# A change to a kernel

A Trainium2 kernel in Tile for eight cores. Each change is traced through the code before it is run; then its result is given, and at the end why.

## The inputs

From the reference program:

~~~python
kernel_name = 'mk_rec_standalone_d1_rec_c916c6'
_drawn_inputs = setup_float32
def setup_float32(seed: int = 0):
    np.random.seed(seed)
    _w = jnp.asarray
    def _rec_inputs():
        import jax
        import jax.numpy as jnp
        _rk = jax.random.key(0)
        r_embedded_features = -0.000611745 + 1.00059 * jax.random.normal(jax.random.fold_in(_rk, 1), (1024, 39, 16), jnp.float32)
        return r_embedded_features
    r_embedded_features = _rec_inputs()
    def _L0_rec_setup():
        import jax, jax.numpy as jnp
        import numpy as np
        B, F0, D = (4096, 39, 16)
        CIN = [128, 128, 128]
        def _cin_layer(X0, Xi, W, b):
            H = W.shape[0]
            F0_, Fi = (X0.shape[1], Xi.shape[1])
            Wr = W.reshape(H, F0_, Fi)
            return jnp.einsum('hjk,bjd,bkd->bhd', Wr, X0, Xi) + b[None, :, None]
        key = jax.random.key(0)
        ks = jax.random.split(key, 4)
        x = jax.random.normal(ks[0], (B, F0, D), dtype=jnp.float32)
        fields = [F0] + CIN
        inp = {'embedded_features': x}
        for i in range(len(CIN)):
            cin = F0 * fields[i]
            cout = fields[i + 1]
            kw = jax.random.fold_in(ks[1], i)
            inp[f'W{i}'] = jax.random.normal(kw, (cout, cin), dtype=jnp.float32) / np.sqrt(cin)
            inp[f'b{i}'] = jnp.zeros((cout,), dtype=jnp.float32)
        return inp
    _L0_rec_all = _L0_rec_setup()
    _L0_rec_in = {k: v for k, v in _L0_rec_all.items() if k in ('W0', 'b0', 'W1', 'b1', 'W2', 'b2', )}
    del _L0_rec_all
    return {
        "r_embedded_features": r_embedded_features,
        "L0_rec_W0": _L0_rec_in["W0"],
        "L0_rec_b0": _L0_rec_in["b0"],
        "L0_rec_W1": _L0_rec_in["W1"],
        "L0_rec_b1": _L0_rec_in["b1"],
        "L0_rec_W2": _L0_rec_in["W2"],
        "L0_rec_b2": _L0_rec_in["b2"],
    }
def setup_float32(seed=0):
    import zlib
    import numpy as np
    out = dict(_drawn_inputs(seed))
    spreads = {'L0_rec_b0': (0.0, 0.1), 'L0_rec_b1': (0.0, 0.1), 'L0_rec_b2': (0.0, 0.1)}
    factors = {}
    for name, (base, spread) in spreads.items():
        noise = np.random.default_rng([zlib.crc32(name.encode()), seed]).standard_normal(out[name].shape)
        drawn = base * np.exp(spread * noise) if base else spread * noise
        out[name] = jnp.asarray(drawn.astype(out[name].dtype))
    for name, factor in factors.items():
        out[name] = (out[name] * factor).astype(out[name].dtype)
    return out
def setup_inputs():
    return {k: jnp.asarray(v).astype(jnp.bfloat16) for k, v in setup_float32(0).items()}
~~~

## The kernel

This version passes the check below.

~~~python
from contextlib import ExitStack
import concourse.bass as bass
from concourse import mybir
from concourse.masks import make_identity
BF = mybir.dt.bfloat16
F32 = mybir.dt.float32
ACTF = mybir.ActivationFunctionType
MULT = mybir.AluOpType.mult
ADD = mybir.AluOpType.add
ET = mybir.EngineType
AXX = mybir.AxisListType.X
F = 39
D = 16
H = 128
P = 128
NB = [16, 32, 32, 32, 16]
NC = len(NB)
B0 = [sum(NB[:c]) for c in range(NC)]
BL = B0[-1]
XR = 59
def input_shard_spec():
    return {"r_embedded_features": (("core_a", "core_b", "hbm"), None, None)}
def view(ap, dims, off=0, parts=None, p0=0):
    p = ap.ap[0]
    return bass.AP(ap.tensor, ap.offset + p0 * p[0] + off, [[p[0], parts or p[1]]] + [list(x) for x in dims])
def kernel(tc, ins, outs):
    nc = tc.nc
    x0 = ins["r_embedded_features"]
    w0, w1, w2 = (ins["L0_rec_W%d" % i] for i in range(3))
    b0, b1, b2 = (ins["L0_rec_b%d" % i] for i in range(3))
    out = outs[0]
    with (
        tc.tile_pool(name="const", bufs=1) as cst,
        tc.tile_pool(name="zp", bufs=3) as zp,
        tc.tile_pool(name="bp", bufs=2) as bp,
        tc.tile_pool(name="ps", bufs=2, space=bass.MemoryType.PSUM) as ps,
        tc.tile_pool(name="ps1", bufs=1, space=bass.MemoryType.PSUM) as ps1,
        tc.tile_pool(name="dr", bufs=1, space=bass.MemoryType.DRAM) as dr,
        ExitStack() as ms,
    ):
        ms.enter_context(tc.manual_schedule(engines={ET.PE, ET.DVE, ET.Activation, ET.SP}))
        def ctile(shape, dt, name):
            return cst.tile(shape, dt, name=name)
        xn = ctile([P, XR, D], BF, "xn")
        wb = ctile([P, 58, F], BF, "wb")
        w1n = ctile([P, F * H], BF, "w1n")
        w2n = ctile([P, F * H], BF, "w2n")
        bb = ctile([P, 3], BF, "bb")
        b2r = ctile([1, H], BF, "b2r")
        w0v = w0[:, :].rearrange("h (j k) -> h j k", j=F)
        def load_w1(a, b):
            nc.sync.dma_start(out=w1n[:, a * H:b * H], in_=w1[:, a * H:b * H])
        nc.sync.dma_start(out=xn[:, 0:F, :], in_=x0[:, :, :])
        nc.scalar.dma_start(out=xn[:, F:XR, :], in_=x0[:, 0:XR - F, :])
        nc.sync.dma_start(out=wb[:, 0:F, :], in_=w0v)
        nc.scalar.dma_start(out=wb[:, F:58, :], in_=w0v[:, 0:58 - F, :])
        ident = ctile([P, P], BF, "ident")
        make_identity(nc, ident[:])
        for i, b in enumerate((b0, b1, b2)):
            nc.gpsimd.dma_start(out=bb[:, i:i + 1], in_=b[:].unsqueeze(1))
        nc.gpsimd.dma_start(out=b2r[:], in_=b2[:].unsqueeze(0))
        load_w1(36, 39)
        load_w1(0, 12)
        load_w1(12, 24)
        sel = ctile([XR, 8, 3, F], BF, "sel")
        nc.vector.tensor_copy(out=sel[:, 7, :, :], in_=view(ident[:], [[0, 3], [1, F]], 0, parts=XR))
        nc.vector.tensor_copy(out=sel[:, 0:7, :, :], in_=view(ident[:], [[3, 7], [1, 3], [1, F]], 0, parts=XR))
        rsel = ctile([P, 4, 4, 32], BF, "rsel")
        for r in range(4):
            nc.vector.tensor_copy(out=rsel[:, r, :, :], in_=view(ident[:], [[0, 4], [4, 32]], r))
        mask = ctile([P, 8], F32, "mask")
        nc.vector.tensor_reduce(out=mask[:], in_=ident[:].rearrange("p (b d) -> p b d", d=D), axis=AXX, op=ADD)
        xq = ctile([P, 16, 40], BF, "xq")
        nc.vector.memset(xq[:, :, 39:40], 1.0)
        ones = ctile([1, P], BF, "ones")
        nc.vector.memset(ones[:], 16.0)
        xt = ctile([XR, 2048], BF, "xt")
        xs = dr.tile([XR, 2048], BF, name="xs")
        tps = []
        for half in range(2):
            tp = ps.tile([XR, 8, P], BF, name="tp", tag="t")
            for d in range(8):
                nc.tensor.transpose(tp[:, d, :], xn[:, :, half * 8 + d], ident[:])
            tps.append(tp)
        def xt_evac(eng, half, ba, bb_):
            dst = xt[:, ba * D:bb_ * D].rearrange("p (b d) -> p d b", d=D)[:, half * 8:half * 8 + 8, :]
            src = tps[half][:, :, ba:bb_]
            if eng == 0:
                nc.scalar.copy(out=dst, in_=src)
            else:
                nc.vector.tensor_copy(out=dst, in_=src)
        e0 = NB[0]
        xt_evac(0, 0, 0, e0)
        xt_evac(0, 1, 0, e0)
        nc.sync.dma_start(out=xs[:, 0:e0 * D], in_=xt[:, 0:e0 * D])
        wa = ctile([P, F, 58], BF, "wa")
        nc.vector.tensor_copy(out=wa[:, :, 0:F], in_=wb[:, 0:F, :])
        nc.vector.tensor_copy(out=wa[:, :, F:58], in_=wb[:, 0:F, 0:58 - F])
        nc.vector.memset(view(wb[:], [[F + 1, F]]), 0.0)
        ws = ctile([P, 7, 3, F], BF, "ws")
        w0t = ctile([117, 7, H], BF, "w0t")
        def w0_add(a, b):
            ns = 3 if b < 7 else 2
            nc.vector.tensor_tensor(out=ws[:, a:b, 0:ns, :], in0=view(wa[:], [[3, b - a], [1, ns], [59, F]], 3 * a),
                                    in1=view(wb[:], [[3 * F, b - a], [F, ns], [F + 1, F]], 3 * F * a), op=ADD)
        def w0_tr(a, b):
            tpw = ps1.tile([117, 4, H], BF, name="tpw", tag="res")
            m = 117 if b < 7 else 78
            for t in range(a, b):
                nc.tensor.transpose(tpw[0:m, t - a, :], view(ws[:], [[1, m]], t * 117), ident[:])
            nc.scalar.copy(out=w0t[0:m, a:b, :], in_=tpw[0:m, 0:b - a, :])
        bf = ctile([P, 3], F32, "bf")
        w0_add(0, 4)
        w0_add(4, 6)
        w0_add(6, 7)
        nc.vector.tensor_copy(out=bf[:], in_=bb[:])
        b2x = ctile([P, 1], F32, "b2x")
        nc.vector.tensor_scalar_mul(out=b2x[:], in0=bf[:, 2:3], scalar1=16.0)
        ar = ctile([117, 2048], BF, "ar")
        xsv = xs[:, :]
        XW = xsv.ap[0][0]
        def xsrc(dims, off):
            return bass.AP(xsv.tensor, xsv.offset + off, [list(x) for x in dims])
        def load_bt(c):
            n, o = NB[c] * D, B0[c] * D
            bt = bp.tile([117, 7, n], BF, name="bt", tag="bt")
            for s in range(3):
                nt = 7 if s < 2 else 6
                nc.sync.dma_start(out=bt[s * F:(s + 1) * F, 0:nt, :], in_=xsrc([[XW, F], [3 * XW, nt], [1, n]], o + s * XW))
            return bt
        def load_xr_nat(c):
            n, o = NB[c] * D, B0[c] * D
            xr = bp.tile([P, 12, n], BF, name="xr", tag="xr")
            nc.sync.dma_start(out=xr[:, 9:12, :], in_=xsrc([[0, 128], [XW, 3], [1, n]], o + 36 * XW))
            return xr
        def load_xr(c, xr, ga, gb, eng=None):
            n, o = NB[c] * D, B0[c] * D
            for j in range(4):
                (eng or nc.sync).dma_start(out=xr[32 * j:32 * j + 32, ga:gb, :],
                                           in_=xsrc([[0, 32], [4 * XW, gb - ga], [1, n]], o + (4 * ga + j) * XW))
        w1t = ctile([P, F, H], BF, "w1t")
        w2t = ctile([P, F, H], BF, "w2t")
        def prep_w(dst, i0, srcs):
            for q in range(0, len(srcs), 8):
                n = min(8, len(srcs) - q)
                tpw = ps.tile([P, 8, H], BF, name="tpw2", tag="t")
                for i in range(n):
                    nc.tensor.transpose(tpw[:, i, :], srcs[q + i], ident[:])
                nc.scalar.copy(out=dst[:, i0 + q:i0 + q + n, :], in_=tpw[:, 0:n, :])
        def w1g(g):
            return [view(w1n[:], [[4, 128]], 4 * g * H + r) for r in range(4)]
        x1 = ctile([P, 2048], BF, "x1")
        def l1_mm(acc, z, m, a, b):
            for t in range(a, b):
                nc.tensor.matmul(acc[:], lhsT=w0t[0:m, t, :], rhs=z[0:m, t - a, :], start=(t == 0), stop=(t == 6))
        def l1_first():
            c, n, o = 0, NB[0] * D, 0
            acc = ps1.tile([P, n], F32, name="acc1", tag="acc1")
            sp = []
            ap_ = ps.tile([117, n], F32, name="selp", tag="g")
            nc.tensor.matmul(ap_[:], lhsT=view(sel[:], [[1, 117]], 7 * 117), rhs=xt[:, 0:n], start=True, stop=True)
            nc.scalar.copy(out=ar[:, 0:n], in_=ap_[:])
            for q in range(4):
                a, b = 2 * q, min(2 * q + 2, 7)
                m = 117 if b < 7 else 78
                bq = ps.tile([117, 2, n], F32, name="selp", tag=("acc2", "g")[q % 2])
                for t in range(a, b):
                    nc.tensor.matmul(bq[0:m, t - a, :], lhsT=view(sel[:], [[1, m]], t * 117), rhs=xt[:, 0:n],
                                     start=True, stop=True)
                z = ctile([117, 2, n], BF, "z0%d" % q)
                nc.vector.tensor_tensor(out=z[0:m, 0:b - a, :], in0=bq[0:m, 0:b - a, :],
                                        in1=view(ar[:], [[0, b - a], [1, n]], 0, parts=m), op=MULT)
                sp.append((z, m, a, b))
            xt_evac(1, 0, e0, P)
            w0_tr(0, 4)
            xt_evac(0, 1, e0, P)
            prep_w(w1t, 36, [view(w1n[:], [[1, 128]], j * H) for j in (36, 37, 38)])
            w0_tr(4, 6)
            w0_tr(6, 7)
            prep_w(w1t, 0, w1g(0) + w1g(1))
            for z, m, a, b in sp:
                l1_mm(acc, z, m, a, b)
            nc.scalar.activation(out=x1[:, 0:n], in_=acc[:], func=ACTF.Identity, bias=bf[:, 0:1])
            xk = bp.tile([P, 4, n], BF, name="xk", tag="xk")
            for h in range(2):
                rp = ps.tile([P, 2, n], F32, name="rp", tag="g")
                for r in range(2):
                    nc.tensor.matmul(rp[:, r, :], lhsT=view(rsel[:], [[1, 128]], (2 * h + r) * 128), rhs=x1[:, 0:n],
                                     start=True, stop=True)
                nc.scalar.copy(out=xk[:, 2 * h:2 * h + 2, :], in_=rp[:])
            return xk
        def layer1(c, bt):
            n, o = NB[c] * D, B0[c] * D
            acc = ps1.tile([P, n], F32, name="acc1", tag="acc1")
            for a, b in ((0, 6), (6, 7)):
                m = 117 if b < 7 else 78
                z = zp.tile([P, b - a, n], BF, name="z", tag="z")
                nc.vector.tensor_tensor(out=z[0:m, :, :], in0=bt[0:m, a:b, :],
                                        in1=view(ar[:], [[0, b - a], [1, n]], o, parts=m), op=MULT)
                l1_mm(acc, z, m, a, b)
            nc.scalar.activation(out=x1[:, o:o + n], in_=acc[:], func=ACTF.Identity, bias=bf[:, 0:1])
            xd = dr.tile([P, n], BF, name="xd%d" % c)
            nc.sync.dma_start(out=xd[:, :], in_=x1[:, o:o + n])
            xk = bp.tile([P, 4, n], BF, name="xk", tag="xk")
            for j in range(4):
                nc.sync.dma_start(out=xk[32 * j:32 * j + 32, :, :], in_=xd[:, :].rearrange("(q r) n -> q r n", r=4))
            return xk
        x2 = ctile([P, 2048], BF, "x2")
        x2t = ctile([P, 16, P], BF, "x2t")
        G = ctile([P, 40, P], BF, "G")
        def l2_nat(c, acc, xr):
            n, o = NB[c] * D, B0[c] * D
            z = zp.tile([P, 3, n], BF, name="z", tag="z")
            nc.vector.tensor_tensor(out=z[:], in0=xr[:, 9:12, :], in1=view(x1[:], [[0, 3], [1, n]], o), op=MULT)
            for i in range(3):
                nc.tensor.matmul(acc[:], lhsT=w1t[:, 36 + i, :], rhs=z[:, i, :], start=(i == 0), stop=False)
        def l2_unit(c, acc, xr, xk, r, ga, gb, last=False):
            n = NB[c] * D
            z = zp.tile([P, gb - ga, n], BF, name="z", tag="z")
            nc.vector.tensor_tensor(out=z[:], in0=xr[:, ga:gb, :], in1=view(xk[:], [[0, gb - ga], [1, n]], r * n), op=MULT)
            for g in range(ga, gb):
                nc.tensor.matmul(acc[:], lhsT=w1t[:, 4 * g + r, :], rhs=z[:, g - ga, :], start=False,
                                 stop=(last and g == gb - 1))
        def l2_end(c, acc):
            n, o = NB[c] * D, B0[c] * D
            nc.scalar.activation(out=x2[:, o:o + n], in_=acc[:], func=ACTF.Identity, bias=bf[:, 1:2])
        bd = ctile([P, 16, 8, 40], BF, "bd")
        def prep_bd_x():
            tpx = ps.tile([P, 16, 40], BF, name="tpx", tag="t")
            for t in range(16):
                nc.tensor.transpose(tpx[:, t, 0:F], xt[0:F, t * 128:(t + 1) * 128], ident[0:F, 0:F])
            nc.scalar.copy(out=xq[:, :, 0:F], in_=tpx[:, :, 0:F])
        def prep_bd(a, b_):
            for b in range(a, b_):
                nc.scalar.activation(out=bd[:, :, b, :], in_=xq[:], func=ACTF.Copy, scale=mask[:, b:b + 1])
        def gram_t(c):
            nt, t0 = NB[c] // 8, B0[c] // 8
            tpx = ps.tile([P, nt, P], BF, name="tpg", tag="t")
            for i in range(nt):
                nc.tensor.transpose(tpx[:, i, :], x2[:, (t0 + i) * 128:(t0 + i + 1) * 128], ident[:])
            nc.scalar.copy(out=x2t[:, t0:t0 + nt, :], in_=tpx[:])
        def gram_g(c):
            nt, t0 = NB[c] // 8, B0[c] // 8
            for i in range(nt):
                t = t0 + i
                gp = ps.tile([P, 8, 40], F32, name="gp", tag="g")
                nc.tensor.matmul(gp[:], lhsT=x2t[:, t, :], rhs=bd[:, t, :, :], start=True, stop=True)
                dst = G[:, :, t * 8:t * 8 + 8].rearrange("p j b -> p b j")
                if c == NC - 1 and i % 2 == 1:
                    nc.vector.tensor_copy(out=dst, in_=gp[:])
                else:
                    nc.scalar.copy(out=dst, in_=gp[:])
        def gather(src, w, name):
            every = ctile([P, 8, w], BF, name)
            with tc.collective(replica_groups=[list(range(8))], shared_outs=[every[:]], sems=1) as cc:
                (recv,) = cc.sems
                inc = cc.remote_dma_broadcast_einops(every[:], src, remote_sem=recv, repeat="R p f -> S p R f")
                cc.wait_inc(recv, inc, acquire=[every[:]])
            return every
        outv = out[:, :].rearrange("(r b) h -> b r h", r=8)
        xr = {0: load_xr_nat(0)}
        load_xr(0, xr[0], 0, 3)
        xk = {0: l1_first()}
        prep_w(w1t, 8, w1g(2))
        load_w1(24, 36)
        load_xr(0, xr[0], 3, 6)
        nc.sync.dma_start(out=xs[:, e0 * D:2048], in_=xt[:, e0 * D:2048])
        load_xr(0, xr[0], 6, 9)
        acc = ps.tile([P, NB[0] * D], F32, name="acc2", tag="acc2")
        l2_nat(0, acc, xr[0])
        for r in range(4):
            l2_unit(0, acc, xr[0], xk[0], r, 0, 3)
        prep_w(w1t, 12, w1g(3) + w1g(4))
        prep_w(w1t, 20, w1g(5))
        for s in range(3):
            nc.sync.dma_start(out=ar[s * F:(s + 1) * F, e0 * D:2048], in_=xsrc([[XW, F], [1, 2048 - e0 * D]], e0 * D))
        bt = load_bt(1)
        xr[1] = load_xr_nat(1)
        load_xr(1, xr[1], 0, 9)
        for r in range(4):
            l2_unit(0, acc, xr[0], xk[0], r, 3, 6)
        prep_w(w1t, 24, w1g(6) + w1g(7))
        prep_w(w1t, 32, w1g(8))
        xk[1] = layer1(1, bt)
        for r in range(4):
            l2_unit(0, acc, xr[0], xk[0], r, 6, 9, r == 3)
        l2_end(0, acc)
        prep_bd_x()
        prep_bd(0, 8)
        bt = load_bt(2)
        w2s = [view(w2n[:], [[1, 128]], j * H) for j in range(F)]
        for c in range(1, NC):
            acc = ps.tile([P, NB[c] * D], F32, name="acc2", tag="acc2")
            l2_nat(c, acc, xr[c])
            gram_t(c - 1)
            if c + 1 < NC:
                xr[c + 1] = load_xr_nat(c + 1)
                load_xr(c + 1, xr[c + 1], 0, 9)
            l2_unit(c, acc, xr[c], xk[c], 0, 0, 9)
            if c + 1 < NC:
                xk[c + 1] = layer1(c + 1, bt)
                if c + 2 < NC:
                    bt = load_bt(c + 2)
            gram_g(c - 1)
            if c == 1:
                nc.sync.dma_start(out=w2n[:], in_=w2[:, :])
            l2_unit(c, acc, xr[c], xk[c], 1, 0, 9)
            if c == 2:
                prep_w(w2t, 0, w2s[0:24])
            if c == 3:
                prep_w(w2t, 24, w2s[24:39])
            if c == NC - 1:
                rb = ctile([P, 2, H], BF, "rb")
                nc.vector.memset(rb[96:P, :, :], 0.0)
                r2p = ps1.tile([P, H], F32, name="r2p", tag="res")
                nc.tensor.matmul(r2p[0:BL, :], lhsT=ones[:, 0:BL], rhs=b2r[:], start=True, stop=False)
                for j in range(F):
                    nc.tensor.matmul(r2p[0:BL, :], lhsT=G[:, j, 0:BL], rhs=w2t[:, j, :], start=False, stop=(j == F - 1))
                nc.scalar.copy(out=rb[0:BL, 1, :], in_=r2p[0:BL, :])
                r1p = ps1.tile([P, H], F32, name="r1p", tag="res")
                nc.tensor.matmul(r1p[0:BL, :], lhsT=G[:, 39, 0:BL], rhs=ident[:], start=True, stop=True)
                nc.scalar.copy(out=rb[0:BL, 0, :], in_=r1p[0:BL, :])
                eb = gather(rb[:].rearrange("p l h -> p (l h)"), 2 * H, "eb")
            l2_unit(c, acc, xr[c], xk[c], 2, 0, 9)
            if c == NC - 2:
                r0p = ps1.tile([P, H], F32, name="r0p", tag="res")
                for d in range(D):
                    nc.tensor.matmul(r0p[:], lhsT=view(x1[:], [[D, 128]], d), rhs=ident[:], start=(d == 0), stop=(d == D - 1))
                r0 = ctile([P, H], BF, "r0")
                nc.scalar.copy(out=r0[:], in_=r0p[:])
                ea = gather(r0[:], H, "ea")
                nc.sync.dma_start(out=outv[:, :, 0:H], in_=ea[:])
            if c < NC - 1:
                l2_unit(c, acc, xr[c], xk[c], 3, 0, 9, True)
            else:
                l2_unit(c, acc, xr[c], xk[c], 3, 0, 5)
                l2_unit(c, acc, xr[c], xk[c], 3, 5, 7)
                l2_unit(c, acc, xr[c], xk[c], 3, 7, 9, True)
            l2_end(c, acc)
        nc.sync.dma_start(out=outv[0:BL, :, H:3 * H], in_=eb[0:BL, :, :])
        c = NC - 1
        gram_t(c)
        gram_g(c)
        nb = NB[c]
        rc = ctile([P, 2, nb], BF, "rc")
        nc.vector.tensor_copy(out=rc[:, 0, :], in_=G[:, 39, BL:P])
        rp = ps1.tile([P, nb], F32, name="rl", tag="res")
        for j in range(F):
            nc.tensor.matmul(rp[:], lhsT=w2t[:, j, :], rhs=G[:, j, BL:P], start=(j == 0), stop=(j == F - 1))
        nc.scalar.activation(out=rc[:, 1, :], in_=rp[:], func=ACTF.Identity, bias=b2x[:])
        ec = gather(rc[:].rearrange("p l b -> p (l b)"), 2 * nb, "ec")
        fin = ctile([8 * nb, 2, H], BF, "fin")
        fp = ps.tile([8 * nb, 2, H], BF, name="fp", tag="t")
        ecc = ctile([P, 2, 8, nb], BF, "ecc")
        nc.vector.tensor_copy(out=ecc[:], in_=ec[:].rearrange("p r (l b) -> p l r b", l=2))
        for l in range(2):
            nc.tensor.transpose(fp[:, l, :], ecc[:, l, :, :].rearrange("p r b -> p (r b)"), ident[:])
        nc.scalar.copy(out=fin[:], in_=fp[:])
        for r in range(8):
            (nc.sync if r % 2 else nc.scalar).dma_start(
                out=out[r * P + BL:(r + 1) * P, H:3 * H], in_=fin[r * nb:(r + 1) * nb, :, :].rearrange("b l h -> b (l h)"))
~~~

## The check

Each version is built for the chip and then run in the instruction-level simulator with its race detector on. The run must end, and the outputs must be finite and agree with the reference within bounds. A version can fail by a data race, a semaphore race, a deadlock, NaN or inf, wrong values, a read of memory that it has not written, or a refusal by the build. The simulator fills memory that was never written with NaN and refuses most reads of bytes that still belong to an earlier tile. Tile gives a tile its slot at its first write; tiles of one tag take their slots in the order in which the code first writes them, while other ready work may be reordered; a deadlock over slots is found when the kernel is built.

## Change 1, to the kernel above

~~~diff
--- before.py
+++ after.py
@@ -13,7 +13,7 @@
 D = 16
 H = 128
 P = 128
-NB = [16, 32, 32, 32, 16]
+NB = [24, 32, 32, 32, 8]
 NC = len(NB)
 B0 = [sum(NB[:c]) for c in range(NC)]
 BL = B0[-1]
@@ -56,24 +56,37 @@
         nc.scalar.dma_start(out=wb[:, F:58, :], in_=w0v[:, 0:58 - F, :])
         ident = ctile([P, P], BF, "ident")
         make_identity(nc, ident[:])
+        load_w1(36, 39)
+        load_w1(0, 12)
         for i, b in enumerate((b0, b1, b2)):
             nc.gpsimd.dma_start(out=bb[:, i:i + 1], in_=b[:].unsqueeze(1))
         nc.gpsimd.dma_start(out=b2r[:], in_=b2[:].unsqueeze(0))
-        load_w1(36, 39)
-        load_w1(0, 12)
+        b1r = ctile([1, H], BF, "b1r")
+        nc.gpsimd.dma_start(out=b1r[:], in_=b1[:].unsqueeze(0))
         load_w1(12, 24)
+        wz = ctile([P, 512], BF, "wz")
+        nc.vector.memset(wz[:], 0.0)
+        def warm(k, n=512):
+            wp = ps1.tile([P, 512], F32, name="wp", tag="res")
+            for _ in range(k):
+                nc.tensor.matmul(wp[:, 0:n], lhsT=wz[:, 0:P], rhs=wz[:, 0:n], start=True, stop=True)
+        warm(5)
         sel = ctile([XR, 8, 3, F], BF, "sel")
         nc.vector.tensor_copy(out=sel[:, 7, :, :], in_=view(ident[:], [[0, 3], [1, F]], 0, parts=XR))
         nc.vector.tensor_copy(out=sel[:, 0:7, :, :], in_=view(ident[:], [[3, 7], [1, 3], [1, F]], 0, parts=XR))
         rsel = ctile([P, 4, 4, 32], BF, "rsel")
-        for r in range(4):
-            nc.vector.tensor_copy(out=rsel[:, r, :, :], in_=view(ident[:], [[0, 4], [4, 32]], r))
         mask = ctile([P, 8], F32, "mask")
-        nc.vector.tensor_reduce(out=mask[:], in_=ident[:].rearrange("p (b d) -> p b d", d=D), axis=AXX, op=ADD)
         xq = ctile([P, 16, 40], BF, "xq")
-        nc.vector.memset(xq[:, :, 39:40], 1.0)
         ones = ctile([1, P], BF, "ones")
-        nc.vector.memset(ones[:], 16.0)
+        one1 = ctile([1, P], BF, "one1")
+        bf = ctile([P, 3], F32, "bf")
+        b2x = ctile([P, 1], F32, "b2x")
+        def small_consts():
+            nc.vector.tensor_reduce(out=mask[:], in_=ident[:].rearrange("p (b d) -> p b d", d=D), axis=AXX, op=ADD)
+            nc.vector.memset(xq[:, :, 39:40], 1.0)
+            nc.vector.memset(ones[:], 16.0)
+            nc.vector.memset(one1[:], 1.0)
+            nc.vector.tensor_scalar_mul(out=b2x[:], in0=bf[:, 2:3], scalar1=16.0)
         xt = ctile([XR, 2048], BF, "xt")
         xs = dr.tile([XR, 2048], BF, name="xs")
         tps = []
@@ -105,17 +118,15 @@
                                     in1=view(wb[:], [[3 * F, b - a], [F, ns], [F + 1, F]], 3 * F * a), op=ADD)
         def w0_tr(a, b):
             tpw = ps1.tile([117, 4, H], BF, name="tpw", tag="res")
-            m = 117 if b < 7 else 78
             for t in range(a, b):
+                m = 117 if t < 6 else 78
                 nc.tensor.transpose(tpw[0:m, t - a, :], view(ws[:], [[1, m]], t * 117), ident[:])
-            nc.scalar.copy(out=w0t[0:m, a:b, :], in_=tpw[0:m, 0:b - a, :])
-        bf = ctile([P, 3], F32, "bf")
+            nc.scalar.copy(out=w0t[0:78, a:b, :], in_=tpw[0:78, 0:b - a, :])
+            b = min(b, 6)
+            nc.scalar.copy(out=w0t[64:117, a:b, :], in_=tpw[64:117, 0:b - a, :])
         w0_add(0, 4)
         w0_add(4, 6)
         w0_add(6, 7)
-        nc.vector.tensor_copy(out=bf[:], in_=bb[:])
-        b2x = ctile([P, 1], F32, "b2x")
-        nc.vector.tensor_scalar_mul(out=b2x[:], in0=bf[:, 2:3], scalar1=16.0)
         ar = ctile([117, 2048], BF, "ar")
         xsv = xs[:, :]
         XW = xsv.ap[0][0]
@@ -124,6 +135,8 @@
         def load_bt(c):
             n, o = NB[c] * D, B0[c] * D
             bt = bp.tile([117, 7, n], BF, name="bt", tag="bt")
+            for s in range(3):
+                nc.sync.dma_start(out=ar[s * F:(s + 1) * F, o:o + n], in_=xsrc([[XW, F], [1, n]], o))
             for s in range(3):
                 nt = 7 if s < 2 else 6
                 nc.sync.dma_start(out=bt[s * F:(s + 1) * F, 0:nt, :], in_=xsrc([[XW, F], [3 * XW, nt], [1, n]], o + s * XW))
@@ -153,41 +166,44 @@
         def l1_mm(acc, z, m, a, b):
             for t in range(a, b):
                 nc.tensor.matmul(acc[:], lhsT=w0t[0:m, t, :], rhs=z[0:m, t - a, :], start=(t == 0), stop=(t == 6))
+        def rep_x1(c):
+            n, o = NB[c] * D, B0[c] * D
+            xk = bp.tile([P, 4, n], BF, name="xk", tag="xk")
+            for r in range(4):
+                rp = ps.tile([P, n], F32, name="rp", tag="g")
+                nc.tensor.matmul(rp[:], lhsT=view(rsel[:], [[1, 128]], r * 128), rhs=x1[:, o:o + n], start=True, stop=True)
+                nc.scalar.copy(out=xk[:, r, :], in_=rp[:])
+            return xk
+        def x1_evac(c, acc):
+            n, o = NB[c] * D, B0[c] * D
+            nc.scalar.activation(out=x1[:, o:o + n], in_=acc[:], func=ACTF.Identity, bias=bf[:, 0:1])
         def l1_first():
-            c, n, o = 0, NB[0] * D, 0
+            n = NB[0] * D
             acc = ps1.tile([P, n], F32, name="acc1", tag="acc1")
-            sp = []
             ap_ = ps.tile([117, n], F32, name="selp", tag="g")
             nc.tensor.matmul(ap_[:], lhsT=view(sel[:], [[1, 117]], 7 * 117), rhs=xt[:, 0:n], start=True, stop=True)
             nc.scalar.copy(out=ar[:, 0:n], in_=ap_[:])
-            for q in range(4):
-                a, b = 2 * q, min(2 * q + 2, 7)
-                m = 117 if b < 7 else 78
-                bq = ps.tile([117, 2, n], F32, name="selp", tag=("acc2", "g")[q % 2])
-                for t in range(a, b):
-                    nc.tensor.matmul(bq[0:m, t - a, :], lhsT=view(sel[:], [[1, m]], t * 117), rhs=xt[:, 0:n],
-                                     start=True, stop=True)
-                z = ctile([117, 2, n], BF, "z0%d" % q)
-                nc.vector.tensor_tensor(out=z[0:m, 0:b - a, :], in0=bq[0:m, 0:b - a, :],
-                                        in1=view(ar[:], [[0, b - a], [1, n]], 0, parts=m), op=MULT)
-                sp.append((z, m, a, b))
+            zs = []
+            for t in range(7):
+                m = 117 if t < 6 else 78
+                bq = ps.tile([117, n], F32, name="selp", tag=("acc2", "g")[t % 2])
+                nc.tensor.matmul(bq[0:m, :], lhsT=view(sel[:], [[1, m]], t * 117), rhs=xt[:, 0:n], start=True, stop=True)
+                z = ctile([117, n], BF, "z0%d" % t)
+                nc.vector.tensor_tensor(out=z[0:m, :], in0=bq[0:m, :], in1=ar[0:m, 0:n], op=MULT)
+                zs.append((z, m))
+                if t == 3:
+                    w0_tr(0, 4)
+                if t == 5:
+                    w0_tr(4, 7)
+            nc.vector.tensor_copy(out=bf[:], in_=bb[:])
+            for r in range(4):
+                nc.scalar.copy(out=rsel[:, r, :, :], in_=view(ident[:], [[0, 4], [4, 32]], r))
+            for t, (z, m) in enumerate(zs):
+                nc.tensor.matmul(acc[:], lhsT=w0t[0:m, t, :], rhs=z[0:m, :], start=(t == 0), stop=(t == 6))
+            x1_evac(0, acc)
             xt_evac(1, 0, e0, P)
-            w0_tr(0, 4)
+            xk = rep_x1(0)
             xt_evac(0, 1, e0, P)
-            prep_w(w1t, 36, [view(w1n[:], [[1, 128]], j * H) for j in (36, 37, 38)])
-            w0_tr(4, 6)
-            w0_tr(6, 7)
-            prep_w(w1t, 0, w1g(0) + w1g(1))
-            for z, m, a, b in sp:
-                l1_mm(acc, z, m, a, b)
-            nc.scalar.activation(out=x1[:, 0:n], in_=acc[:], func=ACTF.Identity, bias=bf[:, 0:1])
-            xk = bp.tile([P, 4, n], BF, name="xk", tag="xk")
-            for h in range(2):
-                rp = ps.tile([P, 2, n], F32, name="rp", tag="g")
-                for r in range(2):
-                    nc.tensor.matmul(rp[:, r, :], lhsT=view(rsel[:], [[1, 128]], (2 * h + r) * 128), rhs=x1[:, 0:n],
-                                     start=True, stop=True)
-                nc.scalar.copy(out=xk[:, 2 * h:2 * h + 2, :], in_=rp[:])
             return xk
         def layer1(c, bt):
             n, o = NB[c] * D, B0[c] * D
@@ -198,7 +214,9 @@
                 nc.vector.tensor_tensor(out=z[0:m, :, :], in0=bt[0:m, a:b, :],
                                         in1=view(ar[:], [[0, b - a], [1, n]], o, parts=m), op=MULT)
                 l1_mm(acc, z, m, a, b)
-            nc.scalar.activation(out=x1[:, o:o + n], in_=acc[:], func=ACTF.Identity, bias=bf[:, 0:1])
+            x1_evac(c, acc)
+            if c == 1:
+                return rep_x1(c)
             xd = dr.tile([P, n], BF, name="xd%d" % c)
             nc.sync.dma_start(out=xd[:, :], in_=x1[:, o:o + n])
             xk = bp.tile([P, 4, n], BF, name="xk", tag="xk")
@@ -208,19 +226,23 @@
         x2 = ctile([P, 2048], BF, "x2")
         x2t = ctile([P, 16, P], BF, "x2t")
         G = ctile([P, 40, P], BF, "G")
+        def l2_mm(c, acc, k, z, start, stop):
+            a, b = (w1t[:, k, :], z) if c < NC - 1 else (z, w1t[:, k, :])
+            nc.tensor.matmul(acc[:], lhsT=a, rhs=b, start=start, stop=stop)
         def l2_nat(c, acc, xr):
             n, o = NB[c] * D, B0[c] * D
             z = zp.tile([P, 3, n], BF, name="z", tag="z")
             nc.vector.tensor_tensor(out=z[:], in0=xr[:, 9:12, :], in1=view(x1[:], [[0, 3], [1, n]], o), op=MULT)
+            if c == NC - 1:
+                nc.tensor.matmul(acc[:], lhsT=one1[:], rhs=b1r[:], start=True, stop=False)
             for i in range(3):
-                nc.tensor.matmul(acc[:], lhsT=w1t[:, 36 + i, :], rhs=z[:, i, :], start=(i == 0), stop=False)
+                l2_mm(c, acc, 36 + i, z[:, i, :], c < NC - 1 and i == 0, False)
         def l2_unit(c, acc, xr, xk, r, ga, gb, last=False):
             n = NB[c] * D
             z = zp.tile([P, gb - ga, n], BF, name="z", tag="z")
             nc.vector.tensor_tensor(out=z[:], in0=xr[:, ga:gb, :], in1=view(xk[:], [[0, gb - ga], [1, n]], r * n), op=MULT)
             for g in range(ga, gb):
-                nc.tensor.matmul(acc[:], lhsT=w1t[:, 4 * g + r, :], rhs=z[:, g - ga, :], start=False,
-                                 stop=(last and g == gb - 1))
+                l2_mm(c, acc, 4 * g + r, z[:, g - ga, :], False, last and g == gb - 1)
         def l2_end(c, acc):
             n, o = NB[c] * D, B0[c] * D
             nc.scalar.activation(out=x2[:, o:o + n], in_=acc[:], func=ACTF.Identity, bias=bf[:, 1:2])
@@ -251,48 +273,54 @@
                 else:
                     nc.scalar.copy(out=dst, in_=gp[:])
         def gather(src, w, name):
-            every = ctile([P, 8, w], BF, name)
+            every = ctile([src.shape[0], 8, w], BF, name)
             with tc.collective(replica_groups=[list(range(8))], shared_outs=[every[:]], sems=1) as cc:
                 (recv,) = cc.sems
                 inc = cc.remote_dma_broadcast_einops(every[:], src, remote_sem=recv, repeat="R p f -> S p R f")
                 cc.wait_inc(recv, inc, acquire=[every[:]])
             return every
         outv = out[:, :].rearrange("(r b) h -> b r h", r=8)
+        load_w1(24, 36)
         xr = {0: load_xr_nat(0)}
-        load_xr(0, xr[0], 0, 3)
+        load_xr(0, xr[0], 0, 4)
         xk = {0: l1_first()}
-        prep_w(w1t, 8, w1g(2))
-        load_w1(24, 36)
-        load_xr(0, xr[0], 3, 6)
         nc.sync.dma_start(out=xs[:, e0 * D:2048], in_=xt[:, e0 * D:2048])
-        load_xr(0, xr[0], 6, 9)
+        load_xr(0, xr[0], 4, 9)
+        prep_w(w1t, 36, [view(w1n[:], [[1, 128]], j * H) for j in (36, 37, 38)])
+        prep_w(w1t, 0, w1g(0) + w1g(1))
+        prep_w(w1t, 8, w1g(2) + w1g(3))
+        bt = load_bt(1)
+        xr[1] = load_xr_nat(1)
+        load_xr(1, xr[1], 0, 4)
+        load_xr(1, xr[1], 4, 9)
         acc = ps.tile([P, NB[0] * D], F32, name="acc2", tag="acc2")
         l2_nat(0, acc, xr[0])
-        for r in range(4):
-            l2_unit(0, acc, xr[0], xk[0], r, 0, 3)
-        prep_w(w1t, 12, w1g(3) + w1g(4))
-        prep_w(w1t, 20, w1g(5))
-        for s in range(3):
-            nc.sync.dma_start(out=ar[s * F:(s + 1) * F, e0 * D:2048], in_=xsrc([[XW, F], [1, 2048 - e0 * D]], e0 * D))
-        bt = load_bt(1)
-        xr[1] = load_xr_nat(1)
-        load_xr(1, xr[1], 0, 9)
-        for r in range(4):
-            l2_unit(0, acc, xr[0], xk[0], r, 3, 6)
+        small_consts()
+        l2_unit(0, acc, xr[0], xk[0], 0, 0, 4)
+        l2_unit(0, acc, xr[0], xk[0], 1, 0, 4)
+        prep_w(w1t, 16, w1g(4) + w1g(5))
+        l2_unit(0, acc, xr[0], xk[0], 2, 0, 4)
+        prep_bd_x()
+        l2_unit(0, acc, xr[0], xk[0], 3, 0, 4)
         prep_w(w1t, 24, w1g(6) + w1g(7))
+        l2_unit(0, acc, xr[0], xk[0], 0, 4, 9)
         prep_w(w1t, 32, w1g(8))
+        l2_unit(0, acc, xr[0], xk[0], 1, 4, 9)
+        prep_bd(0, 2)
         xk[1] = layer1(1, bt)
-        for r in range(4):
-            l2_unit(0, acc, xr[0], xk[0], r, 6, 9, r == 3)
+        bt = load_bt(2)
+        l2_unit(0, acc, xr[0], xk[0], 2, 4, 9)
+        l2_unit(0, acc, xr[0], xk[0], 3, 4, 9, True)
         l2_end(0, acc)
-        prep_bd_x()
-        prep_bd(0, 8)
-        bt = load_bt(2)
         w2s = [view(w2n[:], [[1, 128]], j * H) for j in range(F)]
         for c in range(1, NC):
             acc = ps.tile([P, NB[c] * D], F32, name="acc2", tag="acc2")
+            if c == NC - 1:
+                rb = ctile([P, 2, H], BF, "rb")
             l2_nat(c, acc, xr[c])
             gram_t(c - 1)
+            if c == 1:
+                prep_bd(2, 8)
             if c + 1 < NC:
                 xr[c + 1] = load_xr_nat(c + 1)
                 load_xr(c + 1, xr[c + 1], 0, 9)
@@ -310,8 +338,6 @@
             if c == 3:
                 prep_w(w2t, 24, w2s[24:39])
             if c == NC - 1:
-                rb = ctile([P, 2, H], BF, "rb")
-                nc.vector.memset(rb[96:P, :, :], 0.0)
                 r2p = ps1.tile([P, H], F32, name="r2p", tag="res")
                 nc.tensor.matmul(r2p[0:BL, :], lhsT=ones[:, 0:BL], rhs=b2r[:], start=True, stop=False)
                 for j in range(F):
@@ -320,7 +346,7 @@
                 r1p = ps1.tile([P, H], F32, name="r1p", tag="res")
                 nc.tensor.matmul(r1p[0:BL, :], lhsT=G[:, 39, 0:BL], rhs=ident[:], start=True, stop=True)
                 nc.scalar.copy(out=rb[0:BL, 0, :], in_=r1p[0:BL, :])
-                eb = gather(rb[:].rearrange("p l h -> p (l h)"), 2 * H, "eb")
+                eb = gather(rb[0:BL].rearrange("p l h -> p (l h)"), 2 * H, "eb")
             l2_unit(c, acc, xr[c], xk[c], 2, 0, 9)
             if c == NC - 2:
                 r0p = ps1.tile([P, H], F32, name="r0p", tag="res")
@@ -336,26 +362,23 @@
                 l2_unit(c, acc, xr[c], xk[c], 3, 0, 5)
                 l2_unit(c, acc, xr[c], xk[c], 3, 5, 7)
                 l2_unit(c, acc, xr[c], xk[c], 3, 7, 9, True)
-            l2_end(c, acc)
+            if c < NC - 1:
+                l2_end(c, acc)
+            else:
+                nc.scalar.copy(out=x2t[:, 15, :], in_=acc[:])
         nc.sync.dma_start(out=outv[0:BL, :, H:3 * H], in_=eb[0:BL, :, :])
         c = NC - 1
-        gram_t(c)
         gram_g(c)
         nb = NB[c]
-        rc = ctile([P, 2, nb], BF, "rc")
-        nc.vector.tensor_copy(out=rc[:, 0, :], in_=G[:, 39, BL:P])
         rp = ps1.tile([P, nb], F32, name="rl", tag="res")
         for j in range(F):
             nc.tensor.matmul(rp[:], lhsT=w2t[:, j, :], rhs=G[:, j, BL:P], start=(j == 0), stop=(j == F - 1))
-        nc.scalar.activation(out=rc[:, 1, :], in_=rp[:], func=ACTF.Identity, bias=b2x[:])
-        ec = gather(rc[:].rearrange("p l b -> p (l b)"), 2 * nb, "ec")
-        fin = ctile([8 * nb, 2, H], BF, "fin")
-        fp = ps.tile([8 * nb, 2, H], BF, name="fp", tag="t")
-        ecc = ctile([P, 2, 8, nb], BF, "ecc")
-        nc.vector.tensor_copy(out=ecc[:], in_=ec[:].rearrange("p r (l b) -> p l r b", l=2))
-        for l in range(2):
-            nc.tensor.transpose(fp[:, l, :], ecc[:, l, :, :].rearrange("p r b -> p (r b)"), ident[:])
-        nc.scalar.copy(out=fin[:], in_=fp[:])
-        for r in range(8):
-            (nc.sync if r % 2 else nc.scalar).dma_start(
-                out=out[r * P + BL:(r + 1) * P, H:3 * H], in_=fin[r * nb:(r + 1) * nb, :, :].rearrange("b l h -> b (l h)"))
+        rc = ctile([P, nb], BF, "rc")
+        nc.scalar.activation(out=rc[:], in_=rp[:], func=ACTF.Identity, bias=b2x[:])
+        fp = ps.tile([nb, 2, H], BF, name="fp", tag="t")
+        nc.tensor.transpose(fp[:, 0, :], G[:, 39, BL:P], ident[:])
+        nc.tensor.transpose(fp[:, 1, :], rc[:], ident[:])
+        rl = ctile([nb, 2, H], BF, "rl2")
+        nc.scalar.copy(out=rl[:], in_=fp[:])
+        ec = gather(rl[:].rearrange("p l h -> p (l h)"), 2 * H, "ec")
+        nc.sync.dma_start(out=outv[BL:P, :, H:3 * H], in_=ec[:])
~~~

### Trace

**Step 1. Hunks in order.**
- `NB` becomes `[24, 32, 32, 32, 8]`: widths 384, 512, 512, 512, 128; `BL` = 120.
- The w1 loads move ahead of the bias loads; `b1r`, `wz`, `one1` and `warm(5)` (tag `res`) are new.
- `rsel` moves to ScalarE inside `l1_first`; mask, ones, `xq` column 39 and `b2x` move to `small_consts`; the `bf` write moves to `l1_first`.
- `w0_tr` copies partitions 0:78 and 64:117 separately.
- `load_bt` now loads its own piece of `ar`.
- `l1_first` has one PSUM tile per t, tags `acc2`/`g`; `rep_x1` builds `xk` with four one-bank tiles for chunks 0 and 1.
- `l2_mm` swaps operands for the last chunk and adds b1 by a matmul.
- `gather` sizes `every` by its source.
- The chunk 0 order is rewritten: `prep_w` calls and `l2_unit` ranges 0:4 and 4:9 interleave.
- `rb` loses its memset; the last chunk writes `x2t` directly; the tail gathers `rl`, eight partitions.

**Step 2. Do the PSUM tiles fit?** In `ps`, tags `t`, `g`, `acc2` take two banks each, and in `ps1`, `res` and `acc1` take one each: eight. `selp` at n = 384 is 1536 bytes, `rp` at n = 512 is 2048, and `wp` is 2048. The Trainium skill (PSUM) bounds a matmul output at one bank of 2 KiB. All fit.

**Step 3. Does the warm-up block anything?** `wz` is memset on DVE, then five matmuls write `wp`. The next `res` tile is `tpw`, on the same engine, and `wp` has no reader to wait for. No other engine waits for `wp` in return.

**Step 4. Does `w0_tr(4, 7)` copy unwritten bytes?** For t = 4 and 5, m = 117; for t = 6, m = 78 into `tpw[0:78, 2, :]`. The first copy takes `tpw[0:78, 0:3, :]`, all written. Then `b = min(b, 6)` gives 6, and the second takes `tpw[64:117, 0:2, :]`, also written. `w0t[78:117, 6]` stays unwritten, but the layer reads `w0t[0:m, t, :]` with m = 78 at t = 6. Closed.

**Step 5. Slots in `l1_first`.** `ap_` takes a `g` slot; t = 0, 2 take `acc2`, t = 1 takes the other `g`. At t = 3 the `g` slot of `ap_` is needed, and its only reader is the copy into `ar`, earlier on ScalarE. At t = 4 the `acc2` slot waits for DVE's z of t = 0, which waits only on `ar`. The second `tpw` waits for ScalarE copies that need only PE transposes already issued. The two `tp` tiles hold tag `t` until both `xt_evac` rest calls, and no `prep_w` comes before those. No cycle.

**Step 6. Are the moved constants written before use?** `bf` is copied before `x1_evac(0, acc)`. `rsel` is copied before `rep_x1(0)`. `small_consts()` runs before `prep_bd_x` and `prep_bd`, and after `bf`. `one1` and `ones` are first read at c = 4. All precede their readers.

**Step 7. `ar` pieces.** Chunk 0 comes from `l1_first`; `load_bt(1)` follows the store of `xs[:, e0 * D:2048]`, and calls for 2, 3 and 4 each precede their `layer1`. Every column is covered.

**Step 8. `rep_x1` layout.** Output partition 32a + q receives x1 row 4q + r, the same row the DMA form `"(q r) n -> q r n"` puts there. It agrees with `w1g`, whose column m = 32j + q is 4m + r.

**Step 9. Is each `w1t` column written before the new chunk 0 units read it?** The writer is `dst[:, i0 + q:i0 + q + n, :]` and the reader is `w1t[:, k, :]` with k = `4 * g + r`. Walking the new order:
- `prep_w(w1t, 36, ...)` writes 36 to 38; `l2_nat` reads those.
- `prep_w(w1t, 0, ...)` and `prep_w(w1t, 8, ...)` write 0 to 15. Units over g = 0..3 read at most 4·3 + 3 = 15. Good.
- `prep_w(w1t, 16, w1g(4) + w1g(5))` writes 16 to 23.
- `prep_w(w1t, 24, w1g(6) + w1g(7))` writes 24 to 31.
- `l2_unit(0, acc, xr[0], xk[0], 0, 4, 9)` reads g = 4..8 at r = 0: k = 16, 20, 24, 28, 32.
- `prep_w(w1t, 32, w1g(8))` writes 32 to 35, one line later.

So k = 32 is read before its writer exists in program order. Could another call have written it? The `i0` values for `w1t` are 36, 0, 8, 16, 24 and 32, with lengths 3, 8, 8, 8, 8 and 4; only the last covers 32.

**Step 10. Could scheduling rescue it?** The block is under `manual_schedule` with PE and Activation listed. Even with reordering, Tile tracks dependencies from the order traced: the later copy is a write after the read, so it is made to wait for that matmul. The earlier version placed `prep_w(w1t, 32, w1g(8))` ahead of its 6:9 units; the new split lost that.

**Step 11. What do the bytes hold?** `w1t` is a const tile with its own slot, and columns 32 to 35 have had no write. The matmul takes unwritten bytes as its stationary operand, which the simulator fills with NaN. If that read went unreported, the NaN would enter `acc`, then `x2` for chunk 0 through `l2_end`, then G and the outputs.

**Step 12. Remaining places.** Units r = 1, 2, 3 over 4:9 follow the write and read 33, 34, 35 correctly. For the last chunk, z is `[128, 128]` as stationary operand, so `acc` is (b d) by h, and the `one1`/`b1r` matmul adds b1 per column; `x2t[:, 15, :]` matches t0 = 120/8 = 15. `fp` is `[8, 2, 128]` with legal transposes. `outv[BL:P]` is 8 by 8 by 256, matching `ec`. `eb` has 120 partitions and `rb[0:BL]` is fully written. `prep_bd(0, 2)` and `prep_bd(2, 8)` both precede `gram_g(0)`.

**Step 13. Space.** `wz`, seven z tiles and the larger `ec` add about 6 KiB; the whole comes near 193,000 bytes against about 208 KiB usable.

**Step 14. Weighing.** One fault is certain on every schedule: the chunk 0, r = 0 unit over 4:9 reads `w1t[:, 32, :]` before anything writes it. NaN in the outputs would be its consequence, so the unwritten read is met first. The forecast is a failure as a read of memory never written, with a NaN report as the nearest alternative.

Verdict before the run: it reads memory that it has not written, or goes out of bounds (chance of passing: 3 in 100).

### Result

The version read memory that it had not written, or went out of bounds.

~~~text
concourse.bass_interp.WorkerFailure: Worker process crashed during simulation: 1 (exit code 1), 2 (exit code 1), 3 (exit code 1), 4 (exit code 1), 5 (exit code 1), 6 (exit code 1), 7 (exit code 1), 8 (exit code 1)
Worker 1 raised RuntimeError: Attempt to read data for sbuf tensor w1t_188 (id: 28) accessed memory that's uninitialized
(The other workers' errors are in this exception's `raised`, and on stderr.)
~~~

## Trying a fix

Step 9 found this fault. The message's `w1t_188` is the const tile `w1t`, and its "uninitialized" bytes are column 32, which r = 0 over 4:9 needs at g = 8. The repair must put the writer of columns 32 to 35 before that first unit; no other reader precedes its writer.

~~~diff
--- before.py
+++ after.py
@@ -304,6 +304,6 @@
         l2_unit(0, acc, xr[0], xk[0], 3, 0, 4)
         prep_w(w1t, 24, w1g(6) + w1g(7))
+        prep_w(w1t, 32, w1g(8))
         l2_unit(0, acc, xr[0], xk[0], 0, 4, 9)
-        prep_w(w1t, 32, w1g(8))
         l2_unit(0, acc, xr[0], xk[0], 1, 4, 9)
         prep_bd(0, 2)
~~~

With the two lines swapped, all 39 columns of `w1t` are written before any unit over 4:9. The tag `t` tiles alternate in the same order and each waits only for earlier ScalarE copies; `w1n` up to column 36·128 is already loaded, and no space is added. The remaining risk is a fault the early stop hid, above all in the 120- and 8-partition gathers or the swapped last chunk, whose layouts trace correctly. Chance of passing: 88 in 100.

The patched version passed the check.

The run confirms that the unwritten read is gone and that the gathers and swapped last chunk pass; the patched version was not run on a chip. The patch cures the fault, giving up only the r = 0 unit's place between two `prep_w` calls. "each waits only for earlier ScalarE copies" is false: the slot of the half 0 `tp` also waits for `xt_evac(1, 0, e0, P)`, a VectorE copy.

## Why change 1 failed

The deciding rule is that Tile takes dependencies from traced order, so a writer traced after its reader cannot feed it; the message shows that the simulator refuses the read of uninitialized bytes. Before the change the g = 8 reads sat in the 6:9 units, behind the `prep_w` that filled their columns. By the code, a chip would be harmed too (not run): leftover SBUF bytes would act as the weights of g = 8, r = 0 in chunk 0 and enter `x2`.

The trace in hindsight. The forecast was right, by the real cause, and step 9 decided it. Step 1 is false in part: "The w1 loads move ahead of the bias loads" holds for `load_w1(36, 39)` and `load_w1(0, 12)` only; `load_w1(12, 24)` stays behind them, and `load_w1(24, 36)` moves to just before `load_xr_nat(0)`. Step 1 also gives the b1 matmul to `l2_mm`: `l2_mm` only swaps the operands, and the `one1`/`b1r` matmul stands in `l2_nat`. Step 5 says that z of t = 0 "waits only on `ar`", which is false: it also reads `bq`, so it waits for the matmul that writes it. That matmul is issued earlier, so the step's "No cycle" stands. The result settles that the unwritten read is reported before any NaN could reach the outputs, the doubt left in step 11. The patched version keeps the changes examined in steps 3 to 8 and 12, and its run showed no second fault.

To carry over. When a change re-splits a consumer loop's range and re-interleaves the calls that fill its operand in pieces, list the indices that each piece writes, and check that every index a consumer reads has been written at that point in traced order. The highest index alone is not enough when the pieces are written out of order, as 36 to 38 are here.
